# A change to a kernel

A Trainium2 kernel in Tile. Each change is traced through the code before it is run; then its result is given, and at the end why.

## The inputs

The reference program's inputs, by name, type and shape:

~~~text
x: float32 [6250, 128]
src: int32 [100000]
dst: int32 [100000]
edge_type_32: int32 [100000]
node_type_16: int32 [6250]
L0_gnn_Wk: float32 [2, 16, 128, 128]
L0_gnn_Wq: float32 [2, 16, 128, 128]
L0_gnn_Wv: float32 [2, 16, 128, 128]
L0_gnn_Wa: float32 [2, 16, 128, 128]
L0_gnn_Watt: float32 [2, 8, 32, 16, 16]
L0_gnn_Wmsg: float32 [2, 8, 32, 16, 16]
L0_gnn_pri: float32 [2, 8, 32]
L0_gnn_skip: float32 [2, 16]
L0_gnn_ln_g: float32 [2, 128]
L0_gnn_ln_b: float32 [2, 128]
L0_gnn_ff_w: float32 [128, 128]
L0_gnn_ff_b: float32 [128]
~~~

## The kernel

This version passes the check below. Parts that the changes do not touch are left out, as marked.

~~~python
from contextlib import ExitStack
import concourse.bass as bass
import concourse.tile as tile
from concourse import mybir
from concourse.bass import ds
from concourse.masks import make_identity
from concourse._compat import with_exitstack
F32 = mybir.dt.float32
BF16 = mybir.dt.bfloat16
I32 = mybir.dt.int32
U32 = mybir.dt.uint32
AF = mybir.ActivationFunctionType
ALU = mybir.AluOpType
AX = mybir.AxisListType
PSUM = bass.MemoryType.PSUM
DRAM = bass.MemoryType.DRAM
P = 128
J = 17
BIG = 1.0e30
LN_EPS = 1e-5
SB = 4
NC = 4
# ... lines 23 to 32 stand in the diff
    import math
    gone = P * (1.0 - (1.0 - 1.0 / types) ** (n // P))
    low, high = [0], [0]
    for t in range(1, types):
        share = t / types
        mean = pad + n * share - gone * min(t, AHEAD)
        dev = math.sqrt(n * share * (1 - share))
        low.append(max(0, int((mean - 5.0 * dev) // P) * P))
        high.append(int(mean + 5.0 * dev) + 1)
    assert n / types + pad + 5.0 * math.sqrt(n / types) <= width
    left = n + pad - AHEAD * (gone - 5.0 * math.sqrt(P / 4.0) / 2.0)
    return low, high, -(-int(left) // P)
@with_exitstack
def kernel_body(
    ctx: ExitStack,
    tc: tile.TileContext,
    x: bass.AP,
    src: bass.AP,
    dst: bass.AP,
    etype: bass.AP,
    ntype: bass.AP,
    Wk: bass.AP,
    Wq: bass.AP,
    Wv: bass.AP,
    Wa: bass.AP,
    Watt: bass.AP,
    Wmsg: bass.AP,
    pri: bass.AP,
    skip: bass.AP,
    ln_g: bass.AP,
    ln_b: bass.AP,
    ff_w: bass.AP,
    ff_b: bass.AP,
    out: bass.AP,
):
    nc = tc.nc
    N, D = out.shape
    NP = x.shape[0]
    NT = NP // P
    EC = src.shape[1]
    NCH = EC // J
    L, TY, _, _ = Wk.shape
    _, H, RT, HS, _ = Watt.shape
    HP = H // 2
    TG = RT // 16
    TC = TY // NC
    LOW = bins_of_degrees(P * EC / N)
    CB, MB = len(OWN_SLOTS), len(MIXED_SLOTS)
    KB = list(OWN_SLOTS) * NC + list(MIXED_SLOTS)
    NB = len(KB)
# ... lines 83 to 88 stand in the diff
    NO = [sum(KB[:b]) for b in range(NB)]
    RK = (KB[TOP] - OWN) // REST
    assert KB[TOP] == OWN + RK * REST and RK * REST * H <= P and REST == 2
    PAD = P * EC + P
    STB0 = 4
    NEAR = 64
    assert D == P and H * HS == D and H == 8 and HS == 16 and EC % J == 0 and NP > N and L == 2
    assert max(KB) * H + P <= 512 and max(KB) <= P and min(KB) >= CH and NR >= NP and NB <= P and TY == NC * TC
    WIN = SB * P
    LO, HI, NS = windows_of_types(N, NP - N, TY, WIN)
    assert NS <= NT
    WC = max(HI[t] - LO[t] for t in range(TY)) + WIN
    WB = -(-WC // P)
    assert AHEAD <= SB and AHEAD <= TY and WC >= SB * P
    keep = ctx.enter_context(tc.tile_pool(name="keep", bufs=1))
    wts = ctx.enter_context(tc.tile_pool(name="wts", bufs=1))
    dram = ctx.enter_context(tc.tile_pool(name="dram", bufs=1, space=DRAM))
    tabs = [dram.tile([(NR if l else NP) * RT, 2 * D], F32, name=f"tab{l}") for l in range(L)]
    kvs = dram.tile([PAD, 1], I32, name="kvs")
    typed = dram.tile([NB, P], BF16, name="typed")
    hqx = dram.tile([NR, 3 * D], F32, name="hqx")
    hqd, xrd = hqx[:, :2 * D], hqx[:, 2 * D:]
    qrd = dram.tile([NR, D], F32, name="qrd")
    ident = keep.tile([P, P], F32, name="ident")
    make_identity(nc, ident)
    ell = keep.tile([P, KS], I32, name="ell")
    neg = keep.tile([P, sum(KB)], BF16, name="neg")
    rows_of = keep.tile([P, P], F32, name="rows_of")
    node_of = keep.tile([P, P], F32, name="node_of")
    nth = keep.tile([P, RK], F32, name="nth")
    degr = keep.tile([P, NB], F32, name="degr")
    nonempty = keep.tile([P, NB], F32, name="nonempty")
    start = keep.tile([P, NB], I32, name="start")
    node = keep.tile([P, NB], I32, name="node")
    row2 = keep.tile([P, TG, NB], I32, name="row2")
    alpha = keep.tile([P, L, NB], F32, name="alpha")
    beta = keep.tile([P, L, NB], F32, name="beta")
    over = keep.tile([1, 1], I32, name="over")
    deepest = keep.tile([1, 1], I32, name="deepest")
    tyr = keep.tile([NB, P], BF16, name="tyr")
    all_rows = keep.tile([NB, P], BF16, name="all_rows")
# ... lines 130 to 142 left out
    def load_typed(to, w, queue=nc.scalar):
        return queue.dma_start(to, w.rearrange("t d o -> d t o"))
    by_type = bd.rearrange("p a t c -> p (a t c)")
    assert 2 * RT <= P and H * HS * HS == 2 * RT * 2 * HS
# ... lines 147 to 159 left out
    def spread_edge_weights(by_e):
        nc.vector.tensor_scalar(prit, prit, 1.0 / float(HS) ** 0.5, None, op0=ALU.mult)
# ... lines 162 to 187 left out
    def superblocks_of_slots(many):
# ... lines 189 to 196 left out
        def sums(cut):
            at = [sum(cut[:j]) for j in range(len(cut))]
            return [(i0, k) for i0, k in zip(at, cut)]
# ... lines 200 to 232 left out
    def masked(pool, types, ntb, hT, n):
        for t in types:
            xm = pool.tile([P, SB * P], F32, name="xm", bufs=TC)
            on.vector.scalar_tensor_tensor(xm[:, :n], ntb[:, :n], float(t), hT[:, :n],
# ... lines 237 to 272 left out
    def table_block(pool, ps_pool, kT, vT, i, share, bufs, store, take=None, spare=None):
# ... lines 274 to 296 left out
    pp = prep.enter_context(tc.tile_pool(name="prep", bufs=1))
# ... lines 298 to 320 left out
    rowf = pp.tile([P, 1], F32, name="rowf")
    nc.gpsimd.iota(colf, pattern=[[1, P]], base=0, channel_multiplier=0,
                   allow_small_or_imprecise_dtypes=True)
    nc.gpsimd.iota(rowf, pattern=[[0, 1]], base=0, channel_multiplier=1,
# ... lines 325 to 338 left out
    for t in range(TY):
        nc.gpsimd.memset(base_t[:, 0, t:t + 1], float(LO[t] + 1))
        nc.gpsimd.memset(base_t[:, 1, t:t + 1], float(HI[t] - LO[t]))
# ... lines 342 to 344 left out
    for j in range(BINS):
        if j == 0 or rooms[j] != rooms[j - 1]:
            nc.gpsimd.memset(caps[:, j:], float(rooms[j]))
# ... lines 348 to 360 left out
    nc.vector.tensor_scalar(above, colf, rowf, None, op0=ALU.is_gt)
# ... lines 362 to 379 left out
    nc.vector.tensor_reduce(firstmost, toward, axis=AX.X, op=ALU.max)
    ahead_f = pp.tile([P, AHEAD], F32, name="ahead_f")
    nc.vector.tensor_scalar(ahead_f, firstmost, -float(P), rowend, op0=ALU.mult, op1=ALU.add)
    ahead = pp.tile([P, AHEAD], I32, name="ahead")
    nc.vector.tensor_scalar(ahead, ahead_f, float(NP - 1), None, op0=ALU.min)
    xa = tp.tile([P, SB, D], F32, name="xg", bufs=2)
    for e in range(AHEAD):
        nc.gpsimd.indirect_dma_start(
            out=xa[:, e, :], out_offset=None, in_=x,
            in_offset=bass.IndirectOffsetOnAxis(ap=ahead[:, e:e + 1], axis=0))
# ... lines 390 to 395 left out
    for tg in range(TG):
        nc.vector.tensor_scalar(ahead_rows[:, tg], ahead_f, float(TG), float(tg),
# ... lines 398 to 403 left out
    nc.vector.tensor_scalar(below, colf, rowf, None, op0=ALU.is_lt)
# ... lines 405 to 417 left out
    def put0(st, rows_of_piece):
        put = nc.gpsimd.indirect_dma_start(
            out=tabs[0].rearrange("(n t) c -> n (t c)", t=16),
            out_offset=bass.IndirectOffsetOnAxis(ap=rows_of_piece, axis=0),
            in_=st.rearrange("p t c -> p (t c)"), in_offset=None,
# ... lines 423 to 477 left out
    nc.vector.tensor_reduce(place, got_t.rearrange("p (t i) -> p i t", t=TY), axis=AX.X, op=ALU.add)
# ... lines 479 to 488 left out
    assert nowhere * P >= NP
    cold = pp.tile([P, NT], BF16, name="cold")
    nc.vector.tensor_scalar(cold, colf[:, :NT], -float(nowhere), None, op0=ALU.add)
    inv_ps = pps.tile([P, 2, NS], F32, name="ps")
    cuts = [NT * c // 3 for c in range(4)]
    assert cuts[1] <= cuts[3] - cuts[2]
    for c0, i0 in enumerate(cuts[:3]):
# ... lines 496 to 505 left out
        nc.vector.tensor_scalar(col1[:, :k, 1], col1[:, :k, 1], rowf, None, op0=ALU.mult)
# ... lines 507 to 514 left out
    nc.vector.tensor_scalar(inv2, inv_ps[:, 0], float(P), float(nowhere * P),
# ... lines 516 to 519 left out
    nc.vector.tensor_scalar(inv, place2, float(NP - 1), None, op0=ALU.min)
# ... lines 521 to 525 left out
    def fetch(t):
# ... lines 527 to 529 left out
        for i in range(n):
            nc.gpsimd.indirect_dma_start(
                out=xg[:, i, :], out_offset=None, in_=x,
                in_offset=bass.IndirectOffsetOnAxis(ap=inv[:, old + i:old + i + 1], axis=0))
# ... lines 534 to 539 left out
    nc.vector.tensor_reduce(nfalls[:, 0:1], falls, axis=AX.X, op=ALU.add)
    lowest = pp.tile([P, 1], F32, name="lowest")
    nc.vector.tensor_copy(lowest, dsti[:, 0:1])
    nc.vector.tensor_scalar(nfalls[:, 1:2], dsti[:, EC - 1:], lowest, None, op0=ALU.subtract)
    nc.vector.tensor_scalar(nfalls[:, 1:2], nfalls[:, 1:2], float(NEAR), None, op0=ALU.is_ge)
# ... lines 545 to 547 left out
    nc.vector.scalar_tensor_tensor(kvi, srci, float(RT), eti, op0=ALU.mult, op1=ALU.add)
# ... lines 549 to 553 left out
    for tg in range(TG):
        nc.vector.tensor_scalar(rows1[:, tg], place2, float(TG), float(tg),
# ... lines 556 to 560 left out
    nc.vector.tensor_tensor(first_t[:, 0], runs[:, :, 0], cnts[:, :, 0], op=ALU.subtract)
    nc.vector.tensor_tensor(odd_t[:, 1], runs[:, :, NT - 1], first_t[:, 0], op=ALU.subtract)
    many_left = pp.tile([P, 1], F32, name="many_left")
    nc.vector.tensor_scalar(many_left, runs[:, TY - 1, NT - 1:], float(NS * P + 1), None,
# ... lines 565 to 577 left out
    def settled():
        nc.vector.tensor_tensor(first_t[:, 0], first_t[:, 0], base_t[:, 0], op=ALU.subtract)
# ... lines 580 to 583 left out
        nc.vector.tensor_scalar(odd_t[:, 1], odd_t[:, 1], float(WIN), None, op0=ALU.is_gt)
        nc.vector.tensor_reduce(odd, odd_t.rearrange("p a t -> p (a t)"), axis=AX.X, op=ALU.max)
        nc.vector.tensor_tensor(odd, odd, many_left, op=ALU.max)
        nc.vector.tensor_copy(nti, ntf)
        for i in range(2):
            nc.vector.tensor_scalar(is_row[:, i:i + 1], rowf, float(i), -1.0, op0=ALU.is_equal,
                                    op1=ALU.mult)
    def ordered(got, deg):
# ... lines 592 to 601 left out
        nc.vector.tensor_tensor(ptr, ptr, tot, op=ALU.subtract)
# ... lines 603 to 632 left out
    def degrees(got):
        rel = pp.tile([P, EC + NEAR], F32, name="rel", tag="lo")
        nc.vector.tensor_scalar(rel[:, :EC], dsti, lowest, None, op0=ALU.subtract)
        nc.vector.tensor_scalar(rel[:, EC:], colf[:, :NEAR], -1.0, float(NEAR - 1),
# ... lines 637 to 644 left out
        at = sums[:, 3 * NEAR:5 * NEAR].rearrange("p (a c) -> p a c", a=2)
        nc.vector.tensor_copy(at, parts)
# ... lines 647 to 653 left out
        nc.vector.memset(ends[:, 0:1], float(EC))
        nc.vector.tensor_tensor_scan(ends[:, 1:], near, near, float(EC), op0=ALU.min, op1=ALU.min)
        whole = pp.tile([P, NEAR], I32, name="whole")
        nc.vector.tensor_tensor(whole, ends[:, :NEAR], ends[:, 1:], op=ALU.subtract)
        part = pp.tile([P, 2, NEAR], I32, name="part")
        nc.vector.tensor_single_scalar(part[:, 0], whole, P - 1, op=ALU.bitwise_and)
        nc.vector.tensor_tensor(part[:, 1], whole, part[:, 0], op=ALU.subtract)
# ... lines 661 to 663 left out
        def counts(c0):
            sl = slice(c0, c0 + SB)
            ol = pp2.tile([P, SB, P], BF16, name="ol", tag="oc")
            nc.vector.tensor_tensor(
                ol, at[:, 0, sl].unsqueeze(2).to_broadcast([P, SB, P]),
                colf.unsqueeze(1).to_broadcast([P, SB, P]), op=ALU.is_equal)
            oh = pp2.tile([P, SB, NT], BF16, name="oh", tag="rh", bufs=1)
            nc.vector.tensor_tensor(
                oh, at[:, 1, sl].unsqueeze(2).to_broadcast([P, SB, NT]),
# ... lines 673 to 694 left out
        nc.vector.tensor_tensor(deg_far, deg_far, deg, op=ALU.subtract)
# ... lines 696 to 700 left out
    with tc.If(unsorted > 0):
# ... lines 702 to 708 left out
        with tc.For_i(0, EC, 1) as j:
# ... lines 710 to 715 left out
            nc.gpsimd.indirect_dma_start(
                out=c0, out_offset=None, in_=cnt[:],
                in_offset=bass.IndirectOffsetOnAxis(ap=pair[:, 0:1], axis=0))
# ... lines 719 to 725 left out
            nc.vector.tensor_reduce(n_same, same, axis=AX.X, op=ALU.add)
            n_prior = pp.tile([P, 1], F32, name="n_prior")
            nc.vector.tensor_reduce(n_prior, prior, axis=AX.X, op=ALU.add)
# ... lines 729 to 737 left out
            nc.vector.tensor_scalar(spare, rowf, float(NP), None, op0=ALU.add)
            nc.vector.tensor_tensor(df, df, spare, op=ALU.subtract)
            nc.vector.tensor_tensor(df, df, last, op=ALU.mult)
            to = pp.tile([P, 1], I32, name="to")
            nc.vector.tensor_tensor(to, df, spare, op=ALU.add)
            nc.gpsimd.indirect_dma_start(
                out=cnt[:], out_offset=bass.IndirectOffsetOnAxis(ap=to[:, 0:1], axis=0),
                in_=c1, in_offset=None)
            nc.gpsimd.indirect_dma_start(
                out=order[:], out_offset=bass.IndirectOffsetOnAxis(ap=pos[:, 0:1], axis=0),
                in_=pair, in_offset=None)
# ... lines 749 to 754 left out
    for r in range(N * RT, NR * RT, P):
        n = min(P, NR * RT - r)
        nc.sync.dma_start(tabs[1][r:r + n, :], zeros[:n])
    with tc.manual_schedule(engines={mybir.EngineType.Pool, *engines}):
        def rank_order():
# ... lines 760 to 763 left out
            nc.vector.tensor_scalar(real, nodef, float(N), None, op0=ALU.is_lt)
# ... lines 765 to 769 left out
            nc.vector.tensor_scalar(key, deg, float(LOW), 0.0, op0=ALU.subtract, op1=ALU.max)
            nc.vector.tensor_scalar(key, key, float(BINS - 1), float(BINS - 1),
                                    op0=ALU.min, op1=ALU.subtract)
            nc.vector.scalar_tensor_tensor(key, clsi, float(BINS), key,
                                           op0=ALU.mult, op1=ALU.subtract)
            none = pp.tile([P, NT], F32, name="none")
            nc.vector.tensor_scalar(none, real, -1.0, -float(NR + P), op0=ALU.add, op1=ALU.mult)
# ... lines 777 to 796 left out
            def classes(of):
                return of.rearrange("p (c j) -> p c j", c=NC)
            nc.vector.tensor_copy(many, row_ps)
            for c in range(NC):
# ... lines 801 to 804 left out
            nc.vector.tensor_tensor(classes(placed)[:, :, 1:], classes(upto)[:, :, 1:],
                                    classes(upto)[:, :, :BINS - 1], op=ALU.subtract)
            nc.vector.scalar_tensor_tensor(limits, cls, float(CB * P), upto,
# ... lines 808 to 813 left out
            nc.vector.tensor_tensor(parti[:, 1], placedi, parti[:, 0], op=ALU.subtract)
# ... lines 815 to 819 left out
            past = pp.tile([P, BINS, NC], F32, name="pastkeys")
            nc.vector.tensor_tensor(past.rearrange("p j c -> p c j"), classes(many),
                                    classes(placed), op=ALU.subtract)
# ... lines 823 to 825 left out
            nc.vector.tensor_scalar(full, upto[:, P - 1:P], float(MB * P), None, op0=ALU.is_gt)
# ... lines 827 to 829 left out
            nc.vector.tensor_tensor(pastf, upto, pastf, op=ALU.subtract)
            shifts = placed
            nc.vector.scalar_tensor_tensor(classes(shifts), past.rearrange("p j c -> p c j"),
                                           float(MIXED0), classes(limits),
                                           op0=ALU.add, op1=ALU.subtract)
# ... lines 835 to 837 left out
            room = pp.tile([P, NT], F32, name="past")
            seen = None
            for i0, k in superblocks(NT):
# ... lines 841 to 852 left out
                nc.vector.tensor_reduce(here, oc[:, :k].rearrange("p k c -> p c k"), axis=AX.X,
# ... lines 854 to 859 left out
                for got, what in ((move, shifts), (room, limits)):
# ... lines 861 to 863 left out
                    nc.vector.tensor_reduce(got[:, i0:i0 + k], to[:, :k], axis=AX.X, op=ALU.add)
# ... lines 865 to 867 left out
                nc.vector.tensor_reduce(rank[:, i0:i0 + k], to[:, :k], axis=AX.X, op=ALU.add)
                yield
            nc.vector.scalar_tensor_tensor(move, rank, 0.0, move, op0=ALU.is_ge, op1=ALU.mult)
            nc.vector.tensor_tensor(rank, rank, room, op=ALU.add)
            nc.vector.tensor_tensor(rank, rank, move, op=ALU.add)
            nc.vector.tensor_tensor(rank, rank, nodef, op=ALU.subtract)
# ... lines 874 to 929 left out
            nc.vector.tensor_tensor_scan(upto, ones[:, :NB], gaps[:, 1], float(N + 1),
                                         op0=ALU.mult, op1=ALU.add)
            nc.vector.tensor_tensor(upto, upto, gaps[:, 1], op=ALU.subtract)
# ... lines 933 to 936 left out
            for tg in range(TG):
                nc.vector.tensor_scalar(row2[:, tg], meta[:, 0], float(TG), float(tg - TG),
                                        op0=ALU.mult, op1=ALU.add)
            some = pp.tile([P, NB], I32, name="some")
            nc.vector.tensor_scalar(some, meta[:, 0], -1.0, float(NP - 1),
# ... lines 942 to 951 left out
            for i0, k in superblocks(NB):
                for b in range(i0, i0 + k):
                    nc.gpsimd.indirect_dma_start(
                        out=ell[:, KO[b]:KO[b] + (OWN if b == TOP else KB[b])], out_offset=None,
                        in_=kvs[:],
                        in_offset=bass.IndirectOffsetOnAxis(ap=start[:, b:b + 1], axis=0))
                    nc.vector.tensor_scalar(neg[:, NO[b]:NO[b] + KB[b]], colf[:, :KB[b]],
                                            degr[:, b:b + 1], -BIG, op0=ALU.is_ge, op1=ALU.mult)
# ... lines 960 to 965 left out
                for i in range(k):
                    nc.gpsimd.indirect_dma_start(
                        out=xr[:, i, :], out_offset=None, in_=x,
                        in_offset=bass.IndirectOffsetOnAxis(ap=some[:, i0 + i:i0 + i + 1], axis=0))
# ... lines 970 to 973 left out
                if i0 <= TOP < i0 + k:
                    for _ in beside:
                        pass
                    nc.gpsimd.indirect_dma_start(
                        out=ell[:, KO[TOP] + OWN:KO[TOP] + OWN + REST], out_offset=None, in_=kvs[:],
                        in_offset=bass.IndirectOffsetOnAxis(ap=rest_at[0][:, 0:1], axis=0))
            nc.sync.dma_start(*stored.pop())
            yield "done"
        def limits_of(meta, full, rest_at):
            past = pp.tile([P, 2], F32, name="past_own")
            nc.vector.tensor_scalar(past[:, 0:1], degr[:, TOP:TOP + 1], float(OWN), 0.0,
                                    op0=ALU.subtract, op1=ALU.max)
            many = pp.tile([P, 1], I32, name="many_rows")
            nc.vector.tensor_scalar(many, past[:, 0:1], float(REST - 1), None, op0=ALU.add)
# ... lines 988 to 997 left out
            crowd = pp.tile([P, 1], F32, name="crowd")
            nc.vector.tensor_scalar(crowd, row_ps[:, 1:2], float(P), None, op0=ALU.is_gt)
            nc.vector.tensor_scalar(rows_of, colf, ends[:, 0:1], None, op0=ALU.is_ge)
            nc.vector.scalar_tensor_tensor(rows_of, colf, ends[:, 1:2], rows_of,
                                           op0=ALU.is_lt, op1=ALU.mult)
            say = pp.tile([P, 2], F32, name="say_rows")
            nc.vector.tensor_scalar(say[:, 0:1], ends[:, 0:1], -float(REST), float(OWN),
                                    op0=ALU.mult, op1=ALU.add)
            nc.vector.tensor_tensor(say[:, 0:1], say[:, 0:1], meta[:, 1, TOP:TOP + 1], op=ALU.add)
            nc.vector.tensor_copy(say[:, 1:2], ends[:, 0:1])
            yield
            of_ps = pps.tile([P, P + 2], F32, name="ps")
            nc.tensor.matmul(of_ps[:, P:], rows_of, say, start=True, stop=True)
            nc.tensor.transpose(of_ps[:, :P], rows_of, ident)
            yield
            nc.vector.tensor_copy(node_of, of_ps[:, :P])
            got = pp.tile([P, 2], F32, name="got_rows")
            nc.vector.tensor_copy(got, of_ps[:, P:])
            at = pp.tile([P, 1], I32, name="rest_at")
            nc.vector.scalar_tensor_tensor(at, rowf, float(REST), got[:, 0:1],
                                           op0=ALU.mult, op1=ALU.add)
            rest_at.append(at)
            nc.vector.tensor_tensor(got[:, 1:2], rowf, got[:, 1:2], op=ALU.subtract)
            nc.vector.tensor_scalar(nth, colf[:, :RK], got[:, 1:2], None, op0=ALU.is_equal)
            yield
            onehot = pp.tile([P, NB, TY], F32, name="onehot")
            nc.vector.tensor_tensor(onehot, meta[:, 3].unsqueeze(2).to_broadcast([P, NB, TY]),
                                    colf[:, :TY].unsqueeze(1).to_broadcast([P, NB, TY]),
                                    op=ALU.is_equal)
            for l in range(L):
                sk = sks[l]
                oa = pp.tile([P, NB, TY], F32, name="oa", tag="srci")
                nc.vector.tensor_tensor(oa, onehot, sk.unsqueeze(1).to_broadcast([P, NB, TY]),
                                        op=ALU.mult)
                nc.vector.tensor_reduce(alpha[:, l], oa, axis=AX.X, op=ALU.add)
                nc.vector.tensor_scalar(beta[:, l], alpha[:, l], -1.0, 1.0,
                                        op0=ALU.mult, op1=ALU.add)
                nc.vector.tensor_scalar(alpha[:, l], alpha[:, l], 0.5, None, op0=ALU.mult)
                yield
            room = pp.tile([P, NB], F32, name="room")
            for b in range(NB):
# ... lines 1039 to 1044 stand in the diff
            nc.vector.tensor_tensor(two[:, 0:1], two[:, 0:1], full, op=ALU.max)
            nc.vector.tensor_tensor(two[:, 0:1], two[:, 0:1], crowd, op=ALU.max)
            nc.vector.tensor_reduce(two[:, 1:2], degr, axis=AX.X, op=ALU.max)
            two_ps = pps.tile([2, P], F32, name="ps")
            nc.tensor.transpose(two_ps, two, ident)
            yield
            most = pp.tile([2, 1], F32, name="most")
            nc.vector.tensor_reduce(most, two_ps, axis=AX.X, op=ALU.max)
            mt_ps = pps.tile([1, 2], F32, name="ps")
            nc.tensor.transpose(mt_ps, most, ident[0:2, 0:2])
            yield
            nc.vector.tensor_tensor(over, mt_ps[:, 0:1], odd[0:1, :], op=ALU.max)
            nc.vector.tensor_scalar(deepest, mt_ps[:, 1:2], 1.0, None, op0=ALU.max)
            yield
        ranking = rank_order()
        held = {}
        def first0(got):
            n = spans(0)[1]
            assert HI[0] == 0 and HI[1] <= WIN == n * P
            xg = fetched.pop(0)
            hT, kT, vT = (tp.tile([P, w], F32, name=name)
                          for name, w in (("hT", WB * P), ("kT", WC), ("vT", WC)))
            held.update(enumerate((hT, kT, vT)))
            got.append((kT, vT))
            for i0, k in ((0, 1), (1, n - 1)):
                sl = slice(i0 * P, (i0 + k) * P)
                tr = tnb.tile([P, SB * P], F32, name="tb")
                for i in range(k):
                    put = nc.tensor.transpose(tr[:, i * P:(i + 1) * P], xg[:, i0 + i, :], ident)
                    if i0 + i == 0:
                        behind(put, sorted_first[-1])
                nc.scalar.copy(hT[:, sl], tr[:, :k * P])
                if i0:
                    yield
                for i, yT in enumerate((kT, vT)):
                    ps = tnb.tile([P, SB * P], F32, name="tb")
                    nc.tensor.matmul(ps[:, :k * P], wkqv[:, i, 0, :], hT[:, sl], start=True, stop=True)
                    if i and i0:
                        nc.vector.tensor_copy(yT[:, sl], ps[:, :k * P])
                    else:
                        nc.scalar.copy(yT[:, sl], ps[:, :k * P])
                yield
            settled()
        def linears0(got, t):
# ... lines 1089 to 1092 left out
            at = nc.values_load(shift_t[0:1, t:t + 1], engines=engines, min_val=0,
# ... lines 1094 to 1117 left out
            for i, yT in enumerate((kT, vT)):
                ps = tnb.tile([P, SB * P], F32, name="tb")
                nc.tensor.matmul(ps, wkqv[:, i, t, :], hT[:, ds(at, WIN)], start=True, stop=True)
                yield
                if i:
                    nc.vector.tensor_copy(yT[:, ds(at, WIN)], ps)
                else:
                    nc.scalar.copy(yT[:, ds(at, WIN)], ps)
                yield
            held.clear()
            held.update(enumerate((hT, kT, vT)))
            got.append((kT, vT))
        load_later()
        got, stage = [], ""
        fetch(1)
        first = first0(got)
        for n, _ in enumerate(ahead_work):
            stage = next(ranking, "done")
            if n >= 5:
                next(first, None)
        for _ in first:
            pass
        nc.sync.dma_start(wq0, Wq[0].rearrange("t d o -> d t o"))
        nc.sync.dma_start(wa, Wa[0].rearrange("t d o -> d t o"))
        for t in range(TY):
            b0, _, b1 = spans(t)
            beside = linears0(got, t + 1) if t + 1 < TY else iter(())
            if t + 2 < TY:
                fetch(t + 2)
            for b in range(b0, b1):
                def store(tg, st, b=b):
                    put0(st, rows1[:, tg, b:b + 1])
                share = (1, 3) if stage in ("gathers", "done") else ()
                for half, _ in enumerate(table_block(tp, tnb, *got[t], b - b0, share, STB0, store)):
                    next(beside, None)
                    stage = next(ranking, "done")
            for _ in beside:
                pass
        for _ in ranking:
            pass
    prep.close()
    def arm(fast):
        puts = []
        stream.clear()
# ... lines 1162 to 1169 stand in the diff
        nps = ctx2.enter_context(tc.tile_pool(name="nps", bufs=2 if fast else 5, space=PSUM))
        turn = [0]
        if fast:
            assert max(OWN, *KB[:TOP], *KB[TOP + 1:]) * H <= 2 * D
        tps = ctx2.enter_context(tc.tile_pool(name="tps", bufs=4 if fast else 3, space=PSUM))
        hold, standing = ctx2.enter_context(ExitStack()), {}
        def stand(**tiles):
            hold.close()
            standing.clear()
            if tiles:
                pool = hold.enter_context(tc.tile_pool(name="hold", bufs=1, space=PSUM))
                standing.update((name, pool.tile(shape, F32, name=name))
                                for name, shape in tiles.items())
        sbs = []
        if fast:
            mixed = [(NC * CB + i0, k, range(TY)) for i0, k in superblocks(MB)]
            evenly = sorted(superblocks_of_slots(OWN_SLOTS),
                            key=lambda at: sum(OWN_SLOTS[at[0]:at[0] + at[1]]))
            for c in range(NC):
                cut = [evenly[-1], *evenly[:-1]]
                if c == NC - 1:
                    cut = [(i0 + SB, k) for i0, k in
                           reversed(superblocks_of_slots(OWN_SLOTS[SB:]))]
                    cut += [(i0, 2) for i0 in range(SB - 2, 1, -2)] + [(1, 1), (0, 1)]
                sbs += [(c * CB + i0, k, range(c * TC, (c + 1) * TC)) for i0, k in cut]
                sbs += mixed[c:c + 1]
            assert len(mixed) < NC
        else:
            sbs = [(i0, k, range(TY)) for i0, k in superblocks(NB)]
        def types_of(i0, k):
            ntb = npl.tile([P, SB * P], BF16, name="ntb", bufs=4)
            nc.sync.dma_start(
                ntb[:, :k * P],
                typed.rearrange("b p -> (b p)")[i0 * P:(i0 + k) * P].unsqueeze(0)
                .to_broadcast([P, k * P]))
            return ntb
        def types_made(i0, k):
            by = npl.tile([NB, SB, P], BF16, name="by")
            on.vector.tensor_tensor(by[:, :k], tyr.unsqueeze(1).to_broadcast([NB, k, P]),
                                    ident[:NB, i0:i0 + k].unsqueeze(2).to_broadcast([NB, k, P]),
                                    op=ALU.mult)
# ... lines 1211 to 1218 left out
        def old_rows(of, i0, k):
            hr = npl.tile([P, SB, D], F32, name="hr", bufs=3 if fast else 1)
# ... lines 1221 to 1229 left out
        def queries0(got, i0, k, types):
            hr = old_rows(xrd, i0, k)
            if fast:
# ... lines 1233 to 1240 left out
            q = ep.tile([P, SB, D], F32, name="q")
            yield from q_rows(ps, k, q[:, :k])
            got.append((q, ntb, (hr, None)))
        def queries1(got, i0, k, types):
            hq = ep.tile([P, SB, 3, D], F32, name="hq", tag="st", bufs=STB)
# ... lines 1246 to 1249 left out
        def edges(l):
# ... lines 1251 to 1283 left out
            def query(s, i):
                at = (2 + turn[0] % 2) * D
                turn[0] += 1
                nc.scalar.copy(standing["wq"][:, at:at + D], got[s][0][:, i, :])
                return standing["wq"][:, at:at + D]
# ... lines 1289 to 1293 left out
            def finished(s, i, chunks, kvt, a, sums, den, part=None):
                i0, k, _ = sbs[s]
                b = i0 + i
                K = KB[b]
                j0, j1 = (0, K) if part is None else part
                carried = int(j0 > 0)
                av = a[:, j0:j1, :]
                rest = None
                if i0 + i == TOP:
# ... lines 1303 to 1306 left out
                on.vector.tensor_tensor(
                    av, av, neg[:, NO[b] + j0:NO[b] + j1].unsqueeze(2)
                    .to_broadcast([P, j1 - j0, H]), op=ALU.add)
                yield
                av = a[:, j0:j1 + carried, :]
                if j1 < K:
                    m = a[:, K, :]
                else:
                    m = ep.tile([P, H], F32, name="m")
                on.vector.tensor_reduce(m, av.rearrange("p k h -> p h k"), axis=AX.X, op=ALU.max)
                yield
                on.vector.tensor_tensor(
                    av, av, m.unsqueeze(1).to_broadcast([P, j1 + carried - j0, H]),
                    op=ALU.subtract)
# ... lines 1321 to 1324 left out
                on.scalar.activation(w[:, j0:j1 + carried], av, AF.Exp)
# ... lines 1326 to 1330 left out
                to = ep.tile([P, H], F32, name="den_of") if carried else den[:, i, :]
                on.vector.tensor_reduce(to, w[:, j0:j1].rearrange("p k h -> p h k"),
                                        axis=AX.X, op=ALU.add)
# ... lines 1334 to 1336 left out
                acc = standing["acc"].rearrange("p (k c) -> p k c", k=CH)
                wide = acc.shape[1]
                for j in range(len(chunks) + 1):
                    if j < len(chunks):
                        j0, j1 = chunks[j]
                        v = kvt[j][:, :j1 - j0, D:]
                        parts = [(v, v, j0)] if j else [
                            (acc, v[:, :wide], j0), (v[:, wide:], v[:, wide:], j0 + wide)]
                        for to, of, at in parts:
# ... lines 1346 to 1348 left out
                            on.vector.tensor_tensor(
                                to.rearrange("p k (h d) -> p k h d", h=H),
                                of.rearrange("p k (h d) -> p k h d", h=H),
                                w[:, at:at + c, :].unsqueeze(3).to_broadcast([P, c, H, HS]),
                                op=ALU.mult)
                    if j:
                        j0, j1 = chunks[j - 1]
                        for c0 in range(0 if j > 1 else wide, j1 - j0, wide):
                            c = min(wide, j1 - j0 - c0)
# ... lines 1358 to 1362 left out
                            sums[:, i, :].rearrange("p (h d) -> p h d", h=H),
                            w[:, K, :].unsqueeze(2).to_broadcast([P, H, HS]), op=ALU.mult)
                        on.vector.tensor_tensor(acc[:, 0], acc[:, 0], sums[:, i, :], op=ALU.add)
                    yield
                if rest is not None:
                    wk = rest[:, 3, :RK * REST * H].rearrange("p (r c) -> p r c", r=RK)
                    on.vector.tensor_tensor(
                        wk, wk, nth.unsqueeze(2).to_broadcast([P, RK, REST * H]), op=ALU.mult)
                    wr = rest[:, 3, D:D + REST * H]
                    on.vector.tensor_reduce(wr, wk.rearrange("p r c -> p c r"), axis=AX.X,
                                            op=ALU.add)
                    yield
                    v = rest[:, :REST, D:].rearrange("p k (h d) -> p k h d", h=H)
                    on.vector.tensor_tensor(
                        v, v, wr.rearrange("p (k h) -> p k h", h=H).unsqueeze(3)
                        .to_broadcast([P, REST, H, HS]), op=ALU.mult)
                    on.vector.tensor_tensor(rest[:, 2, D:], rest[:, 0, D:], rest[:, 1, D:],
                                            op=ALU.add)
                    moved(node_of, rest[:, 2, D:], rest[:, 2, :D])
                    yield
                on.vector.tensor_reduce(sums[:, i, :], acc.rearrange("p k c -> p c k"),
                                        axis=AX.X, op=ALU.add)
                if rest is not None:
                    on.vector.tensor_tensor(sums[:, i, :], sums[:, i, :], rest[:, 2, :D],
                                            op=ALU.add)
                if i == k - 1 and (part is None or carried):
                    spread(work, nodes(l, *sbs[s], sums, den, *got[s][1:], lambda gen: table(s, gen)),
                           (42 if l else 33) + (0 if len(sbs[s][2]) == TC else 13 if l else 41),
                           room(s))
            def asking(s):
                if l == 0 and mixed(s + 1):
                    return 26
                return 0.5 * GB[sbs[s][0]]
            def room(s):
                then = min(s + 1, len(sbs) - 1)
                if l or mixed(s):
                    return slots(then) - 0.5 * GB[sbs[then][0]]
                if s + 2 >= len(sbs):
                    return 0.5 * (slots(then) - 0.5 * GB[sbs[then][0]])
                return slots(then) - max(18, asking(then)) + 8
            def mixed(s):
                return l == 0 and s < len(sbs) and len(sbs[s][2]) > TC
            tables = {}
            def pace(s):
                return max(PIECE, 0.9 * slots(s + 2) / (TG * sbs[s][1]))
            def table(s, gen):
                if gen is None:
                    if s - 2 in tables:
                        rush(pieces, tables[s - 2])
                else:
                    tables[s] = gen
                    spread(pieces, gen, 4, PIECE - 1 if s + 4 >= len(sbs) else pace(s))
            before = iter(())
            q = query(0, 0)
            for s, (i0, k, types) in enumerate(sbs):
                asked = None
                if s + 1 < len(sbs):
                    asked = queries(got, *sbs[s + 1])
                    spread(work, asked, 24 if mixed(s + 1) else 11 if l == 0 else 8, asking(s))
                sums = ep.tile([P, SB, D], F32, name="sums")
                den = ep.tile([P, SB, H], F32, name="den")
                for i in range(k):
                    b = i0 + i
                    K = KB[b]
                    a = ep.tile([P, max(KB), H], F32, name="a")
                    own = OWN if b == TOP else K
                    chunks = [(j, min(j + CH, own)) for j in range(0, own, CH)]
                    if b == TOP:
                        chunks.append((OWN, OWN + REST))
                    kvt = []
                    then = []
                    def steps():
                        for _ in range(2 if s + 2 >= len(sbs) else 1):
                            step()
                    def step(end=False):
                        if next(before, then) is then and not then:
                            if i + 1 < k:
                                then.append(query(s, i + 1))
                            elif asked and (end or work == [] or all(w[0] is not asked
                                                                     for w in work)):
                                rush(work, asked)
                                then.append(query(s + 1, 0))
                    cut = 0
                    if b == sbs[-1][0] + sbs[-1][1] - 1:
                        cut = (K - 2 * CH) // CH
                        assert cut > 0 and (K + 1) * H <= 2 * D and K < max(KB)
                    for j0, j1 in chunks:
# ... lines 1450 to 1462 stand in the diff
                                    after(get, put, "rows of the table")
                                puts.clear()
                            elif at == KO[sbs[0][0]]:
                                for load in load_next(nc.sync):
                                    after(load, get, "the first table goes first")
                        kk = kv[:, :c, :D]
                        rest = b == TOP and j0 == OWN
                        if rest:
                            moved(rows_of, got[s][0][:, i, :], kv[:, 2, :D])
                        of = kv[:, 2, :D] if rest else q
                        stream[nc.vector] = nc.vector.tensor_tensor(
                            kk, kk, of.unsqueeze(1).to_broadcast([P, c, D]), op=ALU.mult)
                        steps()
                        tick(c / 3)
                        to = (kv[:, 3, D:D + c * H].rearrange("p (k h) -> p k h", h=H) if rest
                              else a[:, j0:j1, :])
                        nc.vector.tensor_reduce(to, kk.rearrange("p k (h d) -> p k h d", h=H),
                                                axis=AX.X, op=ALU.add)
                        if rest:
                            nc.vector.tensor_tensor(
                                kv[:, 3, :RK * c * H].rearrange("p (r c) -> p r c", r=RK),
                                nth.unsqueeze(2).to_broadcast([P, RK, c * H]),
                                kv[:, 3, D:D + c * H].unsqueeze(1).to_broadcast([P, RK, c * H]),
                                op=ALU.mult)
                        if cut and len(kvt) == cut:
                            for _ in before:
                                pass
                            before = finished(s, i, chunks[:cut], kvt[:cut], a, sums, den,
                                              (0, j1))
                        steps()
                        tick(c / 3)
                        steps()
                        tick(c / 3)
                        leave()
                    for _ in before:
                        pass
                    if not then:
                        step(end=True)
                    before = finished(s, i, chunks[cut:], kvt[cut:], a, sums, den,
                                      (chunks[cut][0], K) if cut else None)
                    q = then[0] if then else None
# ... lines 1504 to 1521 left out
        def normalized(acc, den, i0, k):
            rd = ep.tile([P, SB, H], F32, name="rd")
# ... lines 1524 to 1529 left out
            hag = ep.tile([P, SB, D], F32, name="hag", bufs=1)
# ... lines 1531 to 1578 left out
        def nodes(l, i0, k, types, sums, den, ntb, hr, table):
# ... lines 1580 to 1582 left out
            final = fast and i0 == sbs[-1][0]
# ... lines 1584 to 1612 left out
            for i in range(k):
                on.vector.scalar_tensor_tensor(hs[:, i, :], hs[:, i, :], mv[:, i, 0:1], gt[:, l],
                                               op0=ALU.subtract, op1=ALU.mult)
# ... lines 1616 to 1625 left out
            if not last:
                if fast and i0 == sbs[0][0]:
                    spread_edge_weights(turned(
                        [tps.tile([P, SB * P], F32, name="tb") for _ in range(2)]))
                if fast and len(types) > TC:
# ... lines 1631 to 1649 left out
                elif fast:
# ... lines 1651 to 1694 left out
            for i in range(k):
                on.vector.tensor_scalar(o[:, i, :], f[:, i * P:(i + 1) * P], mv[:, i, 0:1],
                                        rs[:, i:i + 1], op0=ALU.subtract, op1=ALU.mult)
                if fast and not final:
# ... lines 1699 to 1707 left out
        def scatter(tg, st, b):
            put = nc.gpsimd.indirect_dma_start(
                out=tabs[1].rearrange("(n t) c -> n (t c)", t=16),
                out_offset=bass.IndirectOffsetOnAxis(ap=row2[:, tg, b:b + 1], axis=0),
                in_=st.rearrange("p t c -> p (t c)"), in_offset=None,
# ... lines 1713 to 1715 left out
            if fast:
# ... lines 1717 to 1719 left out
        def spare(n):
            return standing.get(f"spare{n % 2}")
        def pieces_of(i0, k, kT, vT, final=False):
# ... lines 1723 to 1727 left out
            for i in range(k):
                def store(tg, st, b=i0 + i):
                    late.append([8, (tg, st, b)])
                yield from steps(table_block(ep, tps, kT, vT, i, (1, 3) if final else (), STB,
                                             store, spare=spare))
            while late and not fast:
                later()
        def put_out(o, i0, i):
            b = i0 + i
            put = nc.gpsimd.indirect_dma_start(
                out=out, out_offset=bass.IndirectOffsetOnAxis(ap=node[:, b:b + 1], axis=0),
                in_=o[:, i, :], in_offset=None, bounds_check=N - 1, oob_is_err=False)
            if fast:
# ... lines 1741 to 1743 left out
        def edges_any(l):
            with tc.tile_pool(name="sp", bufs=1) as sp:
# ... lines 1746 to 1764 left out
                with tc.For_i(0, rounds, 1):
                    for b in range(NB):
                        ki = sp.tile([P, 1], I32, name="ki", bufs=2)
                        nc.gpsimd.indirect_dma_start(
                            out=ki, out_offset=None, in_=kvs[:],
                            in_offset=bass.IndirectOffsetOnAxis(ap=pos[:, b:b + 1], axis=0))
                        kv = sp.tile([P, 2 * D], F32, name="skv", bufs=2)
                        nc.gpsimd.indirect_dma_start(
                            out=kv, out_offset=None, in_=tabs[l][:],
                            in_offset=bass.IndirectOffsetOnAxis(ap=ki[:, 0:1], axis=0))
# ... lines 1775 to 1777 left out
                        nc.vector.tensor_tensor(kv[:, :D], kv[:, :D], qa[:, b, :], op=ALU.mult)
                        e = sp.tile([P, 2, H], F32, name="se", bufs=2)
                        a = sp.tile([P, H], F32, name="sa", bufs=2)
                        nc.vector.tensor_reduce(a, kv[:, :D].rearrange("p (h d) -> p h d", h=H),
                                                axis=AX.X, op=ALU.add)
# ... lines 1783 to 1785 left out
                        nc.vector.tensor_tensor(e[:, 0], m[:, b, :], mn, op=ALU.subtract)
                        nc.vector.tensor_tensor(e[:, 1], a, mn, op=ALU.subtract)
# ... lines 1788 to 1791 left out
                        for what, w in ((acc[:, b, :], e[:, 0]), (kv[:, D:], e[:, 1])):
# ... lines 1793 to 1795 left out
                        nc.vector.tensor_tensor(acc[:, b, :], acc[:, b, :], kv[:, D:], op=ALU.add)
                    nc.vector.tensor_scalar(left, left, -1.0, None, op0=ALU.add)
                    nc.vector.tensor_scalar(pos, pos, 1.0, float(PAD - 1),
# ... lines 1799 to 1810 left out
        if not fast:
            for i0, k in superblocks(NT):
# ... lines 1813 to 1824 left out
                for i in range(k):
                    def store(tg, st, b=i0 + i):
                        nc.sync.dma_start(
                            tabs[0].rearrange("(n g t) c -> g n (t c)", g=TG, t=16)[
                                tg, b * P:(b + 1) * P, :],
                            st.rearrange("p t c -> p (t c)"))
                    for _ in table_block(ep, tps, outs[0], outs[1], i, (), STB, store):
                        pass
        for l in range(L):
            if l == 0:
                if not fast:
# ... lines 1836 to 1840 left out
            if fast:
# ... lines 1842 to 1859 left out
def kernel(**inputs):
# ... lines 1861 to 1878 left out
    for name, a in given.items():
# ... lines 1880 to 1887 left out
~~~

## The check

Each version is built for the chip and then run in the instruction-level simulator with its race detector on. The run must end, and the outputs must be finite and agree with the reference within bounds. A version can fail by a data race, a semaphore race, a deadlock, NaN or inf, wrong values, a read of memory that it has not written, or a refusal by the build. The simulator fills memory that was never written with NaN and refuses most reads of bytes that still belong to an earlier tile. Tile gives a tile its slot at its first write; tiles of one tag take their slots in the order in which the code first writes them, while other ready work may be reordered; a deadlock over slots is found when the kernel is built.

## Change 1, to the kernel above

~~~diff
--- before.py
+++ after.py
@@ -23,10 +23,13 @@
 BINS = P // NC
 CH = 4
 PIECE = 6
+RING = 12
 def bins_of_degrees(lam):
     return max(0, int(lam - 3.0 * lam ** 0.5))
 OWN_SLOTS = (25, 21, 19, 18, 17, 16, 15, 15, 14, 12, 11)
 MIXED_SLOTS = (42, 20, 16, 14, 9)
+FEW = {(0, 22): 112, (0, 23): 80, (0, 24): 48, (1, 20): 112, (7, 14): 96, (8, 13): 112, (10, 10): 112}
+FEW_MIXED = {(1, 17): 112, (1, 18): 112, (1, 19): 112, (2, 13): 96, (2, 14): 96, (2, 15): 96}
 OWN, REST = 26, 2
 AHEAD = 4
 def windows_of_types(n, pad, types, width):
@@ -83,6 +86,11 @@
     MIXED0 = NC * CB * P
     NR = NB * P
     TOP = NC * CB
+    few = {(c * CB + b, j): n for c in range(NC) for (b, j), n in FEW.items()}
+    few.update(((NC * CB + b, j), n) for (b, j), n in FEW_MIXED.items())
+    assert all(n % 16 == 0 and j < KB[b] and (b, j - 1) not in few or few[b, j - 1] >= n
+               for (b, j), n in few.items())
+    assert all(j == KB[b] - 1 or (b, j + 1) in few for b, j in few)
     GB = [OWN + REST if b == TOP else KB[b] for b in range(NB)]
     KO = [sum(GB[:b]) for b in range(NB)]
     KS = sum(GB)
@@ -1039,6 +1047,15 @@
                 nc.vector.memset(room[:, b:b + 1], float(KB[b]))
                 if b % 4 == 3:
                     yield
+            beyond = pp.tile([P, 1], F32, name="beyond")
+            for (b, j), n in few.items():
+                if b < CB or b >= TOP:
+                    nc.vector.tensor_scalar(beyond, rowf, float(n), None, op0=ALU.is_ge)
+                    nc.vector.tensor_tensor(room[:, b:b + 1], room[:, b:b + 1], beyond,
+                                            op=ALU.subtract)
+            for c in range(1, NC):
+                nc.vector.tensor_copy(room[:, c * CB:(c + 1) * CB], room[:, :CB])
+            yield
             two = pp.tile([P, 2], F32, name="two")
             nc.vector.tensor_tensor(room, degr, room, op=ALU.is_gt)
             nc.vector.tensor_reduce(two[:, 0:1], room, axis=AX.X, op=ALU.max)
@@ -1162,8 +1179,10 @@
         if fast:
             on.hold()
         outs_put, results = [], []
+        fed, filled = [0], set()
         STB = 3 if fast else 2
         ep = ctx2.enter_context(tc.tile_pool(name="ep", bufs=2))
+        ring = ep.tile([P, RING * CH, 2 * D], F32, name="ring", bufs=1) if fast else None
         npl = ctx2.enter_context(tc.tile_pool(name="npl", bufs=1))
         eps = npl.tile([P, 1], F32, name="eps")
         nc.vector.memset(eps, LN_EPS)
@@ -1450,13 +1469,19 @@
                         c = j1 - j0
                         if b == sbs[-1][0] + sbs[-1][1] - 1 and j1 > K - 2 * CH:
                             closing.append(b)
-                        kv = ep.tile([P, CH, 2 * D], F32, name="kv", bufs=12)
+                        chunk = fed[0] % RING
+                        fed[0] += 1
+                        kv = ring[:, chunk * CH:(chunk + 1) * CH]
                         kvt.append(kv)
                         for j in range(j0, j1):
                             at = KO[b] + j
+                            n = few.get((b, j), P)
+                            if (chunk, j - j0) not in filled:
+                                filled.add((chunk, j - j0))
+                                n = P
                             get = nc.gpsimd.indirect_dma_start(
-                                out=kv[:, j - j0, :], out_offset=None, in_=tabs[l][:],
-                                in_offset=bass.IndirectOffsetOnAxis(ap=ell[:, at:at + 1], axis=0))
+                                out=kv[:n, j - j0, :], out_offset=None, in_=tabs[l][:],
+                                in_offset=bass.IndirectOffsetOnAxis(ap=ell[:n, at:at + 1], axis=0))
                             gathered[0] = True
                             if l == 1:
                                 for put in puts:
~~~

### Trace

1. The hunks, in order.
   - Constants: `RING = 12`, `FEW`, `FEW_MIXED`.
   - `few`: absolute block and column to a partition count, with two build-time asserts.
   - `limits_of`: a new [P, 1] tile `beyond`, and edits of `room` that lower some rows before the `is_gt` test that feeds `over`.
   - `arm`: `fed`, `filled`, and one tile `ring` of [P, 48, 256] F32 in `ep` with bufs=1.
   - `edges`: `kv` becomes a view of `ring`. The gather writes `kv[:n, ...]` with `ell[:n, ...]`, where n is P on the first fill of a (chunk, position).

2. Asserts. `OWN_SLOTS` gives KB 25, 21, 19, 18, 17, 16, 15, 15, 14, 12, 11. The last columns are (0,24), (1,20), (7,14), (8,13) and (10,10), all present in `FEW`. The mixed KB are 42, 20, 16, 14, 9, whose last columns (1,19) and (2,15) are present. Counts do not rise with j: 112, 80, 48 for block 0; 112 three times; 96 three times. The `and ... or` reads as "no predecessor, or predecessor >= n", which holds. All counts are multiples of 16. Both asserts hold.

3. Space. Old: `kv` [P, 4, 256] F32 is 4096 bytes, times 12, 49152 bytes. New: 48 * 1024 = 49152 bytes, allocated only if `fast`. `beyond` adds one small [P, 1] tile. This closes.

4. Does `room` match the skipped partitions? For block 0, rows below 48 keep 25; rows 48..79 lose one (24); rows 80..111 lose two (23); rows 112 and up lose three (22). The gather skips column 24 for p >= 48, column 23 for p >= 80 and column 22 for p >= 112. So a row with degr <= room never needs a skipped column. Blocks 11 to 43 get their `room` from `tensor_copy(room[:, c * CB:(c + 1) * CB], room[:, :CB])`, and `few` repeats per c, so they agree. Blocks 45 and 46 satisfy `b >= TOP` (44). A row over its room raises `two[:, 0:1]`, hence `over`. The dispatch from `over` to the two arms is in lines left out.

5. Operands there: `rowf` comes from the iota with `channel_multiplier=1` and is still read in the same function for `at`. `beyond` is written before each subtract. All of it is on VectorE in SBUF, with dependencies recorded by the tile framework, so reusing `beyond` is ordered. The extra `yield` lengthens `ranking` by one, and `for _ in ranking: pass` drains it. This closes.

6. What lies in partitions n..127 at a partial gather? `filled` is keyed (chunk, j - j0) and filled in code order; the first write of each key uses n = P. Layer 1 uses the same `ring` and `filled`, so nothing is unwritten. `filled` is made anew in each `arm` together with its ring. No NaN from fresh memory.

7. Can the stale rows poison the result? The stale K half holds an older k*q product, multiplied by q again in `kk`. It is reduced into `a`, then `neg` is added. For a skipped column j >= degr, `neg` is -1e30 in bf16. A stale logit is of ordinary size, so the sum is about -1e30, and exp after subtracting the maximum is 0. V times 0 is 0 for finite V. Repeated multiplication is limited: a (chunk, position) is reused on every twelfth chunk and only a few columns per block are partial, so full gathers refresh it often. Nothing comes near 1e22.

8. Rows of degree 0: every column is -1e30, the difference is 0 and every weight is 1, so stale V enters `sums`. It is finite. The original also summed unrelated gathered rows there, and `nonempty` is kept for such rows; its use is not printed.

9. Scratch in the ring: the rest chunk of `TOP` writes `kv[:, 2, :D]`, `kv[:, 3, ...]` and `rest[:, 2, D:]`. Could a later partial gather leave -1e30 there to be multiplied by q? The `nth` product of position 3 is formed before `neg` is added, and that addition goes to `a`. In `finished`, `wk` is then used as weights multiplying V, so it ends finite and small; the line that fills it is left out. A position whose only write was scratch is not in `filled`, so its first gather is still full. This closes as far as the lines show.

10. The largest question: does a view of one tile lose the protection that 12 rotating tiles gave? A gather into chunk c is ordered after accesses already traced on the same bytes. A read traced after the gather would see new data. So the reads of the chunk 12 earlier must be traced first. `for _ in before: pass` at the end of each block drains the block before it, so only the immediately preceding block can be late.

11. Chunk counts: KB 25 gives 7, 21 gives 6, 19 to 17 give 5, `TOP` gives 7 + 1 = 8, block 45 gives 5.
    - 7 then 6: chunk m = 5 of the second block reuses chunk 0 of the first, and m steps of three have run, so 15 advances of `finished`. Its chunk 0 is multiplied in the j = 0 pass, after the mask, maximum, subtract, exp and denominator stages, no later than roughly the ninth advance.
    - 8 then 5 (`TOP`, then 45): m = 4 reuses chunk 0 of `TOP` after 12 advances. About seven are needed, counting one per omitted gap. The margin is not certain, since lines 1303 to 1306, 1321 to 1324, 1326 to 1330 and 1334 to 1336 are left out.
    - Last block: 6 then 7, m = 6 reuses chunk 0, but the `cut` branch has drained `before` when `len(kvt) == 4`. Its own first part reads chunks of the same block, at most 7 of 12 slots.

12. A further test of the case of `TOP`, then 45: in the old code the gather at m = 4 needed the slot of that same chunk 0. The multiply `kk` at m = 4 follows with no `step` between. Had the read come later in VectorE's order, that multiply would have waited for a gather waiting for a later VectorE instruction, unless work was reordered. The passing code therefore favours the reads being traced before. How `on.hold()` delays instructions is not printed.

13. Partial overlap: a partial gather writes [:n]; the following multiply reads and writes all P rows, and the V reads cover all P. These depend on both the partial gather and older accesses. A later full gather must wait for all the reads. The tracker orders by overlap of accesses within a tile, as other column-wise tiles here need. The Trainium skill says a DMA's completion semaphore, not queue order, gives the order; the framework emits those waits. No hand-made wait was removed.

14. DMA legality: an SBUF destination of 48, 80, 96 or 112 partitions starting at 0, with offsets from the same rows, issued on GpSimd, which the Trainium skill's DMA page allows for indirect transfers. The source indices are unchanged values of `ell`.

15. Weighing: no certain fault was found. The riskiest access is the gather at the fifth chunk of block 45, reusing the first chunk of `TOP`; it is closed by the three `steps()` per chunk. What remains uncertain is the omitted yields and held instructions, which could turn it into wrong values. The forecast is a pass.

Verdict before the run: it passes the check (chance of passing: 75 in 100).

### Result

The version passed the check. It also gave the right result on a Trainium2 chip.

## Why change 1 passed

A near version read memory that it had not written, or went out of bounds:

~~~text
RuntimeError: Attempt to read data for sbuf tensor kv_6826 (id: 591) accessed memory that's potentially conflicting with
  - kv_6524 (line 1471, id: 552)
~~~

From that version to this one:

~~~diff
--- before.py
+++ after.py
@@ -1180,6 +1180,8 @@
             on.hold()
         outs_put, results = [], []
+        fed, filled = [0], set()
         STB = 3 if fast else 2
         ep = ctx2.enter_context(tc.tile_pool(name="ep", bufs=2))
+        ring = ep.tile([P, RING * CH, 2 * D], F32, name="ring", bufs=1) if fast else None
         npl = ctx2.enter_context(tc.tile_pool(name="npl", bufs=1))
         eps = npl.tile([P, 1], F32, name="eps")
@@ -1421,5 +1423,4 @@
                 return l == 0 and s < len(sbs) and len(sbs[s][2]) > TC
             tables = {}
-            fed, filled = [0], set()
             def pace(s):
                 return max(PIECE, 0.9 * slots(s + 2) / (TG * sbs[s][1]))
@@ -1469,8 +1470,8 @@
                         if b == sbs[-1][0] + sbs[-1][1] - 1 and j1 > K - 2 * CH:
                             closing.append(b)
-                        kv = ep.tile([P, CH, 2 * D], F32, name="kv", bufs=RING)
-                        kvt.append(kv)
                         chunk = fed[0] % RING
                         fed[0] += 1
+                        kv = ring[:, chunk * CH:(chunk + 1) * CH]
+                        kvt.append(kv)
                         for j in range(j0, j1):
                             at = KO[b] + j
~~~

The easiest break is the read of rows that a partial gather leaves alone. `out=kv[:n, j - j0, :]` may write 48 to 112 partitions, while `nc.vector.tensor_tensor(kk, kk, ...)` reads all 128.

Two lines keep that legal. `ring = ep.tile([P, RING * CH, 2 * D], F32, name="ring", bufs=1)` makes the buffer one tile, so the old rows belong to the tile being read. The test `if (chunk, j - j0) not in filled` sets `n = P` at the first gather into each position, so every row has been written.

The values are then harmless: `beyond` lowers `room`, so a row needing a skipped column raises `over`; otherwise `neg` masks that column in every row that has an edge (step 8 takes the rows of degree 0).

The near version kept `kv = ep.tile([P, CH, 2 * D], F32, name="kv", bufs=RING)`. Each call made a new tile, and `filled` could not carry ownership from one to the next. The message names the pair: a read of `kv_6826` touched bytes conflicting with `kv_6524`. The message gives no partition, but the bytes can only be rows from a partial `n` up: before change 1 the same twelve rotating `kv` tiles, gathered in full, passed.

The deciding rule is the stated check, confirmed by the message: most reads of an earlier tile's bytes through a later one are refused. It is not a chip rule taken from the Trainium skill. The pass on the chip is shown for this version only.

The trace in hindsight. The forecast was right. Step 6 decided it: one `ring`, shared by both layers, with `n = P` at the first write of each key. Steps 4 and 7 complete it with `room` and the mask. Step 6 did not say that twelve rotating `kv` tiles would be refused, and step 15 ranked chunk reuse as the riskiest access instead.

The printed lines do not settle step 5's claim that the extra `yield` lengthens `ranking` by one: `limits_of` fills `rest_at`, and `rank_order` reads `rest_at[0]` right after `for _ in beside: pass`, so that loop may be what drains it.

Step 11's "roughly the ninth advance" rests on omitted yields, step 4 on the omitted dispatch from `over`, and steps 8 and 9 on omitted uses. The pass settles the doubt about reuse of `TOP`'s first chunk for the built order and tested inputs; the fallback arm's use with `over` set is not shown.

To carry over. When a gather is cut to fewer partitions than its readers use, check that the remaining rows were written earlier through the same tile, and that masking makes their old values harmless.
